# A change to a kernel

A Trainium2 kernel in Tile. Each change is traced through the code before it is run; then its result is given, and at the end why.

## The inputs

The reference program's inputs, by name, type and shape:

~~~text
L0_attn_inputs: float32 [8, 1024, 128]
L0_attn_ln_gamma: float32 [128]
L0_attn_ln_beta: float32 [128]
L0_attn_Wq: float32 [16, 16]
L0_attn_bq: float32 [16]
L0_attn_Wk: float32 [16, 16]
L0_attn_bk: float32 [16]
L0_attn_Wv: float32 [16, 16]
L0_attn_bv: float32 [16]
L0_attn_Wp: float32 [16, 16]
L0_attn_u_bias: float32 [8, 16]
L0_attn_v_bias: float32 [8, 16]
L0_attn_Wo: float32 [128, 128]
L0_attn_bo: float32 [128]
L0_ffn_Wr1: float32 [128, 64]
L0_ffn_br1: float32 [64]
L0_ffn_ln_scale: float32 [64]
L0_ffn_ln_bias: float32 [64]
L0_ffn_Wr2: float32 [64, 8]
L0_ffn_br2: float32 [8]
L0_ffn_W1: float32 [8, 128, 1024]
L0_ffn_b1: float32 [8, 1024]
L0_ffn_W2: float32 [8, 512, 128]
L0_ffn_b2: float32 [8, 128]
~~~

## The kernel

This version passes the check below. Parts that the changes do not touch are left out, as marked.

~~~python
import math
# ... lines 2 to 13 stand in the diff
PSUM = bass.MemoryType.PSUM
P = 128
NB, S, D = 8, 1024, 128
H, DH = 8, 16
HG = 4
NG = H // HG
NT = S // P
NTT = NB * NT
QB = 512
NQ = S // QB
TQ = QB // P
# ... lines 25 to 30 stand in the diff
C_SEL4, C_SELD, C_BM, C_ONE = 1280, 1284, 1288, 1296
C_END = 1297
def _constants():
    div = np.exp(np.arange(0, D, 2, dtype=np.float32) * np.float32(-math.log(10000.0) / D))
    w = div.astype(np.float64)
    cst = np.zeros((P, C_END))
    tab_c = np.ones((P, NG, S + 1))
    tab_s = np.zeros((P, NG, S + 1))
    tab_p = np.zeros((P, NG, S))
    pos = np.arange(S + 1, dtype=np.float64)
    for j in range(HG):
        r = 32 * j
        cst[r:r + DH, C_SEL4 + j] = 1.0
        cst[r + DH, C_SELD + j] = 1.0
        cst[r + DH:r + 32, C_ONE] = 1.0
    for h in range(H):
        g, j = divmod(h, HG)
        cst[DH * h:DH * h + DH, C_BM + h] = 1.0
        for d in range(DH):
            cst[DH * h + d, C_PPAD + 128 * g + 32 * j + d] = 1.0
        for f in range(DH // 2):
            wf = w[DH // 2 * h + f]
            a, b = DH * h + 2 * f, DH * h + 2 * f + 1
            ra, rb = 32 * j + DH + 2 * f, 32 * j + DH + 2 * f + 1
            for kind, delta in ((0, S - 1), (2, -1)):
                base = C_RPAD + 512 * g + 128 * kind
                c, s = math.cos(delta * wf), math.sin(delta * wf)
                cst[a, base + ra], cst[b, base + ra] = c, -s
                cst[a, base + rb], cst[b, base + rb] = s, c
                base += 128
                cst[a, base + rb], cst[b, base + rb] = c, -s
                cst[a, base + ra], cst[b, base + ra] = s, c
            tab_c[ra, g] = tab_c[rb, g] = np.cos(pos * wf)
            tab_s[ra, g] = np.sin(pos * wf)
            tab_s[rb, g] = -np.sin(pos * wf)
            tab_p[ra, g] = np.sin(pos[:S] * wf)
# ... lines 67 to 80 stand in the diff
    while live:
        for item in list(live):
            for _ in range(item[1]):
                try:
                    next(item[0])
                except StopIteration:
                    live.remove(item)
                    break
@with_exitstack
def kernel_body(ctx: ExitStack, tc: tile.TileContext, a: dict, out: bass.AP):
    nc = tc.nc
    x_v = a["inputs"].rearrange("b (n p) e -> p (b n) e", p=P)
    out_v = out.rearrange("b (n p) e -> p (b n) e", p=P)
    keep = ctx.enter_context(tc.tile_pool(name="keep", bufs=1))
    xall = keep.tile([P, NTT, D], F32, name="xall")
    for b in range(NB):
        nc.sync.dma_start(xall[:, b * NT:(b + 1) * NT, :], x_v[:, b * NT:(b + 1) * NT, :])
    ident = keep.tile([P, P], F32, name="ident")
# ... lines 99 to 112 stand in the diff
    r1 = keep.tile([P, NTT], F32, name="r1")
    def rsqrt(pool, r, var, eps, tag):
        v = pool.tile([P, NTT], F32, name=f"rv_{tag}", tag="rs_v")
        nc.vector.tensor_scalar(v, var, float(eps), None, ALU.add)
        s = pool.tile([P, NTT], F32, name=f"rs_{tag}", tag="rs_s")
        nc.scalar.activation(s, v, AF.Sqrt)
        nc.vector.reciprocal(r, s)
        nc.vector.tensor_tensor(s, r, r, ALU.mult)
        nc.vector.tensor_tensor(s, s, v, ALU.mult)
        nc.vector.tensor_scalar(s, s, -0.5, 1.5, ALU.mult, ALU.add)
        nc.vector.tensor_tensor(r, r, s, ALU.mult)
    def moments(pool, mv, src, n):
        st = pool.tile([P, 6], F32, name=f"st_{n}", tag="bnst")
        nc.vector.bn_stats(st, src)
        nc.vector.bn_aggr(mv[:, n, :], st)
    def col(mv, k):
        return mv[:, :, k:k + 1].rearrange("p n o -> p (n o)")
    with ExitStack() as at:
        acst = at.enter_context(tc.tile_pool(name="acst", bufs=1))
        ps_sc = at.enter_context(tc.tile_pool(name="ps_sc", bufs=2, space=PSUM))
        ps_ms = at.enter_context(tc.tile_pool(name="ps_ms", bufs=3, space=PSUM))
        ps_av = at.enter_context(tc.tile_pool(name="ps_av", bufs=1, space=PSUM))
        def wide(name):
            return ps_sc.tile([P, 2, QB], F32, name=name, tag="sc")
        def bank(name):
            return ps_ms.tile([P, QB], F32, name=name, tag="ms")
        cst = acst.tile([P, C_END], F32, name="cst")
        nc.scalar.dma_start(cst, a["cst"])
        tabc = acst.tile([P, NG, S + 1], F32, name="tabc")
        tabs = acst.tile([P, NG, S + 1], F32, name="tabs")
        tabp = acst.tile([P, NG, S], F32, name="tabp")
        gb = acst.tile([P, 2], F32, name="gb")
        sel4 = cst[:, C_SEL4:C_SEL4 + HG]
        seld = cst[:, C_SELD:C_SELD + HG]
        onecol = cst[:, C_ONE:C_ONE + 1]
        identb = acst.tile([P, P], BF16, name="identb")
        make_identity(nc, identb)
        def mask(name, width, base, chan, step):
            m = acst.tile([P, width], BF16, name=name)
            nc.gpsimd.memset(m, 0.0)
            nc.gpsimd.affine_select(out=m, in_=m, compare_op=ALU.is_ge, fill=BIG, base=base,
                                    pattern=[[step, width]], channel_multiplier=chan)
            return m
        mu = mask("mu", P + 1, -2, -1, 1)
        ml = mask("ml", P, 0, 1, -1)
        wq_p = [acst.tile([P, HG, 32], F32, name=f"wq_p{g}") for g in range(NG)]
        wk_p = [acst.tile([P, HG, 32], F32, name=f"wk_p{g}") for g in range(NG)]
        wv_p = [acst.tile([P, HG, 32], F32, name=f"wv_p{g}") for g in range(NG)]
        wo_p = [acst.tile([P, D], F32, name=f"wo_p{g}") for g in range(NG)]
        wc = [acst.tile([P, 4, P], F32, name=f"wc{g}") for g in range(NG)]
        bias = [acst.tile([P, 6], F32, name=f"bias{g}") for g in range(NG)]
        bv_bc = acst.tile([P, HG, 32], F32, name="bv_bc")
        with tc.tile_pool(name="setup", bufs=1) as sp:
            small = sp.tile([DH, 4, DH], F32, name="small")
            for i, n in enumerate(("Wq", "Wk", "Wv", "Wp")):
                nc.scalar.dma_start(small[:, i, :], a[n])
            sb = sp.tile([DH, 3], F32, name="sb")
            for i, n in enumerate(("bq", "bk", "bv")):
                nc.scalar.dma_start(sb[:, i:i + 1], a[n].rearrange("(p o) -> p o", o=1))
            rep = sp.tile([DH, P], F32, name="rep")
            nc.scalar.dma_start(rep, a["rep"])
            uv = sp.tile([P, 2], F32, name="uv")
            for i, n in enumerate(("u_bias", "v_bias")):
                nc.scalar.dma_start(uv[:, i:i + 1], a[n].rearrange("h (d o) -> (h d) o", o=1))
            for i, n in enumerate(("ln_gamma", "ln_beta")):
                nc.scalar.dma_start(gb[:, i:i + 1], a[n].rearrange("(p o) -> p o", o=1))
            row = sp.tile([1, DH + DR + NE], F32, name="row")
            nc.scalar.dma_start(row[:, 0:DH], a["bv"].rearrange("(o p) -> o p", o=1))
            nc.scalar.dma_start(row[:, DH:DH + DR], a["br1"].rearrange("(o p) -> o p", o=1))
            nc.scalar.dma_start(row[:, DH + DR:], a["br2"].rearrange("(o p) -> o p", o=1))
            for g in range(NG):
                nc.vector.memset(wo_p[g], 0.0)
                for j in range(HG):
                    h = HG * g + j
                    nc.scalar.dma_start(wo_p[g][32 * j:32 * j + DH, :], a["Wo"][DH * h:DH * h + DH, :])
# ... lines 188 to 205 stand in the diff
            rp = sp.tile([P, 67], F32, name="rp")
            nc.vector.tensor_copy(rp, pr[:, 0:67])
            pb = bank("pb")
            nc.tensor.matmul(pb[:, 0:DH + DR + NE], lhsT=ones[0:1, :], rhs=row, start=True, stop=True)
            nc.vector.tensor_copy(rows_bc, pb[:, 0:DH + DR + NE])
            nc.vector.memset(bv_bc, 1.0)
            nc.vector.tensor_copy(bv_bc[:, :, 0:DH], rows_bc[:, 0:DH].unsqueeze(1).to_broadcast([P, HG, DH]))
            def blocks(dst, i, h0, n):
                nc.vector.tensor_tensor(
                    dst,
                    rp[:, DH * i:DH * i + DH].unsqueeze(1).to_broadcast([P, n, DH]),
                    cst[:, C_BM + h0:C_BM + h0 + n].unsqueeze(2).to_broadcast([P, n, DH]),
                    ALU.mult,
                )
            for g in range(NG):
                for i, t in ((0, wq_p[g]), (1, wk_p[g]), (2, wv_p[g])):
                    nc.vector.memset(t, 0.0)
                    blocks(t[:, :, 0:DH], i, HG * g, HG)
            wq_b = sp.tile([P, H, DH], F32, name="wq_b")
            blocks(wq_b, 0, 0, H)
            wp_b = sp.tile([P, H, DH], F32, name="wp_b")
            blocks(wp_b, 3, 0, H)
            pt = bank("pt")
            nc.tensor.transpose(pt[:, 0:P], wq_b.rearrange("p h d -> p (h d)"), ident)
            wqT = sp.tile([P, P], F32, name="wqT")
            nc.vector.tensor_copy(wqT, pt[:, 0:P])
            bcol = sp.tile([P, 2], F32, name="bcol")
            nc.vector.tensor_tensor(bcol, uv, rp[:, 64:65].to_broadcast([P, 2]), ALU.add)
            for g in range(NG):
                ppad = cst[:, C_PPAD + P * g:C_PPAD + P * g + P]
                pg = bank(f"pg{g}")
                nc.tensor.matmul(pg, lhsT=wp_b.rearrange("p h d -> p (h d)"),
                                 rhs=cst[:, C_RPAD + 512 * g:C_RPAD + 512 * g + 512], start=True, stop=True)
                gm = sp.tile([P, 4, P], F32, name=f"gm{g}")
                nc.vector.tensor_copy(gm.rearrange("p k c -> p (k c)"), pg)
                pm = bank(f"pm{g}")
                nc.tensor.matmul(pm, lhsT=wqT, rhs=gm.rearrange("p k c -> p (k c)"), start=True, stop=True)
                nc.vector.tensor_copy(wc[g].rearrange("p k c -> p (k c)"), pm)
                nc.vector.tensor_tensor(wc[g][:, 0, :], wc[g][:, 0, :], wq_p[g].rearrange("p j c -> p (j c)"), ALU.add)
                pc = bank(f"pc{g}")
                for k in range(4):
                    nc.tensor.matmul(pc[:, k:k + 1], lhsT=gm[:, k, :], rhs=bcol[:, 1:2], start=True, stop=(k % 2 == 1))
                    if k % 2 == 0:
                        nc.tensor.matmul(pc[:, k:k + 1], lhsT=ppad, rhs=bcol[:, 0:1], start=False, stop=True)
# ... lines 250 to 260 stand in the diff
            r1b = sp.tile([P, NTT], F32, name="r1b")
            rsqrt(sp, r1, col(mv1, 1), 1e-5, "a")
            nc.vector.tensor_tensor(var2, r1, r1, ALU.mult)
            nc.vector.tensor_tensor(var2, var2, col(mv1, 1), ALU.mult)
            rsqrt(sp, r1b, var2, 1e-5, "b")
            nc.vector.tensor_tensor(r1, r1, r1b, ALU.mult)
        ap1 = at.enter_context(tc.tile_pool(name="ap1", bufs=1))
        ap2 = at.enter_context(tc.tile_pool(name="ap2", bufs=2))
        ap3 = at.enter_context(tc.tile_pool(name="ap3", bufs=3))
        def normed(pool, b, mean, r, name):
            sl = slice(b * NT, (b + 1) * NT)
            t = pool.tile([P, NT, D], F32, name=name, tag="xn")
            nc.gpsimd.tensor_tensor(t, xall[:, sl, :], mean[:, sl].unsqueeze(2).to_broadcast([P, NT, D]), ALU.subtract)
            nc.gpsimd.tensor_tensor(t, t, r[:, sl].unsqueeze(2).to_broadcast([P, NT, D]), ALU.mult)
            return t
        def prepare(b):
            xn = normed(ap1, b, col(mv1, 0), r1, f"xn{b}")
            pt = wide(f"xt{b}")
            flat = pt.rearrange("p c q -> p (c q)")
            for n in range(NT):
                nc.tensor.transpose(flat[:, n * P:(n + 1) * P], xn[:, n, :], ident)
            xt = ap2.tile([P, S + 1], F32, name=f"xT{b}", tag="xT")
            nc.scalar.activation(xt[:, 0:S], flat, AF.Identity, bias=gb[:, 1:2], scale=gb[:, 0:1])
            nc.gpsimd.memset(xt[:, S:S + 1], 0.0)
            return xt
        def flat(t):
            return t.rearrange("p j c -> p (j c)")
        def spread(src, name):
            nb = ap1.tile([P, QB], F32, name=f"nb_{name}", tag="nb")
            nc.vector.tensor_copy(nb.rearrange("p (n x) -> p n x", x=32), src.unsqueeze(2).to_broadcast([P, TQ * HG, 32]))
            ps = bank(name)
            for n in range(TQ):
                nc.tensor.transpose(ps[:, n * P:(n + 1) * P], nb[:, n * P:(n + 1) * P], ident)
            return ps
        def project(b, g, xt, s):
            u = f"{b}_{g}"
            ql = ap2.tile([P, S], F32, name=f"ql{u}", tag="ql")
            qu = ap2.tile([P, S], F32, name=f"qu{u}", tag="qu")
            ka = ap2.tile([P, S], F32, name=f"ka{u}", tag="ka")
            vt = ap2.tile([P, S + 1], F32, name=f"vt{u}", tag="vt")
            va = ap2.tile([P, NT, P], F32, name=f"va{u}", tag="va")
            bd = ap2.tile([P, NT, HG], F32, name=f"bd{u}", tag="bd")
            s.update(ql=ql, qu=qu, ka=ka, vt=vt, va=va, bd=bd)
            bs = bias[g]
            for hf in range(NQ):
                c0 = hf * QB
                for up, dst in ((0, ql), (1, qu)):
                    k, o = 2 * up, c0 + up
                    pq = wide(f"pq{u}_{hf}_{up}")
                    if up:
                        nc.tensor.matmul(pq[:, 0, :], lhsT=flat(wq_p[g]), rhs=xt[:, c0:c0 + QB], start=True, stop=False)
                    nc.tensor.matmul(pq[:, 0, :], lhsT=wc[g][:, k, :], rhs=xt[:, o:o + QB], start=not up, stop=True)
                    nc.tensor.matmul(pq[:, 1, :], lhsT=wc[g][:, k + 1, :], rhs=xt[:, o:o + QB], start=True, stop=True)
                    t1 = ap1.tile([P, QB], F32, name=f"t1{u}_{hf}_{up}", tag="t1")
                    t2 = ap1.tile([P, QB], F32, name=f"t2{u}_{hf}_{up}", tag="t2")
                    nc.vector.scalar_tensor_tensor(t1, pq[:, 0, :], bs[:, k:k + 1], tabc[:, g, o:o + QB], ALU.add, ALU.mult)
                    nc.vector.scalar_tensor_tensor(t2, pq[:, 1, :], bs[:, k + 1:k + 2], tabs[:, g, o:o + QB], ALU.add, ALU.mult)
                    nc.gpsimd.tensor_tensor(dst[:, c0:c0 + QB], t1, t2, ALU.add)
                    yield
                pk = wide(f"pk{u}_{hf}")
                nc.tensor.matmul(pk[:, 0, :], lhsT=flat(wk_p[g]), rhs=xt[:, c0:c0 + QB], start=True, stop=True)
                nc.tensor.matmul(pk[:, 1, :], lhsT=flat(wv_p[g]), rhs=xt[:, c0:c0 + QB], start=True, stop=True)
                nc.vector.scalar_tensor_tensor(ka[:, c0:c0 + QB], pk[:, 0, :], bs[:, 4:5], tabp[:, g, c0:c0 + QB], ALU.add, ALU.add)
                nc.scalar.activation(vt[:, c0:c0 + QB], pk[:, 1, :], AF.Identity, bias=bs[:, 5:6])
                yield
            nc.gpsimd.memset(vt[:, S:S + 1], 0.0)
            pd = ap1.tile([P, S], F32, name=f"pd{u}", tag="pd")
            nc.gpsimd.tensor_tensor(pd[:, 0:S - 1], ql[:, 0:S - 1], ka[:, 1:S], ALU.mult)
            nc.gpsimd.memset(pd[:, S - 1:S], BIG)
            pv = wide(f"pv{u}").rearrange("p c (n x) -> p (c n) x", x=P)
            for n in range(NT):
                nc.tensor.matmul(pv[:, n, :], lhsT=xt[:, n * P:(n + 1) * P], rhs=flat(wv_p[g]), start=True, stop=True)
            nc.vector.tensor_tensor(va, pv, flat(bv_bc).unsqueeze(1).to_broadcast([P, NT, P]), ALU.add)
            yield
            pb_ = bank(f"pb{u}")
            for n in range(NT):
                nc.tensor.matmul(pb_[:, n * HG:(n + 1) * HG], lhsT=pd[:, n * P:(n + 1) * P], rhs=sel4, start=True, stop=True)
            nc.vector.tensor_copy(flat(bd), pb_[:, 0:NT * HG])
            yield
        def attend(b, g, s):
            u = f"{b}_{g}"
            ql, qu, ka, vt, va, bd = (s[k] for k in ("ql", "qu", "ka", "vt", "va", "bd"))
            neg = ap2.tile([P, NT, HG], F32, name=f"neg{u}", tag="neg")
            avs = {}
            def score(qt, j):
                r, qc = slice(32 * j, 32 * j + 32), slice(qt * P, qt * P + P)
                dg = bank(f"dg{u}_{qt}_{j}")[:, 0:P]
                t = wide(f"sc{u}_{qt}_{j}")
                above = []
                for c in range(NQ):
# ... lines 351 to 359 left out
                    if hi > lo:
                        above.append((c, lo, hi, k0 + lo - qt * P))
# ... lines 362 to 366 left out
                mx = ap3.tile([P, 3], F32, name=f"mx{u}_{qt}_{j}", tag="mx")
                nc.vector.tensor_reduce(mx[:, 0:1], dg, AX.X, ALU.max)
                nc.vector.tensor_reduce(mx[:, 1:2], tf, AX.X, ALU.max)
                nc.vector.tensor_copy(mx[:, 2:3], bd[:, qt, j:j + 1])
                nm = neg[:, qt, j:j + 1]
                nc.vector.tensor_reduce(nm, mx, AX.X, ALU.max, negate=True)
                et = ap3.tile([P, S], F32, name=f"et{u}_{qt}_{j}", tag="et")
                ed = ap3.tile([P, P], F32, name=f"ed{u}_{qt}_{j}", tag="ed")
                nc.scalar.activation(ed, dg, AF.Exp, bias=nm)
                nc.scalar.activation(et, tf, AF.Exp, bias=nm)
                nc.gpsimd.tensor_tensor(et[:, qc], et[:, qc], ed, ALU.add)
                return qt, j, et
            def turn(qt, j, et):
                eT = ap3.tile([P, NT, P], F32, name=f"eT{u}_{qt}_{j}", tag="eT")
                for c in range(NQ):
                    ps = bank(f"tp{u}_{qt}_{j}_{c}")
                    for n in range(TQ):
                        k = c * QB + n * P
                        nc.tensor.transpose(ps[:, n * P:(n + 1) * P], et[:, k:k + P], ident)
                    dst = eT[:, c * TQ:(c + 1) * TQ, :].rearrange("p n q -> p (n q)")
                    if c == 0:
                        nc.scalar.copy(dst, ps)
# ... lines 389 to 391 left out
            def weigh(qt, j, eT):
                q, n = divmod(qt, TQ)
                if (n, j) == (0, 0):
                    avs[q] = ps_av.tile([P, QB], F32, name=f"av{u}_{q}", tag="av")
                o = avs[q][32 * j:32 * j + 32, n * P:(n + 1) * P]
                for kt in range(NT):
                    nc.tensor.matmul(o, lhsT=va[:, kt, 32 * j:32 * j + 32], rhs=eT[:, kt, :],
                                     start=(kt == 0), stop=(kt == NT - 1))
                return q if (n, j) == (TQ - 1, HG - 1) else None
            def close(q):
                q0, t0 = q * QB, q * TQ
                eb = ap2.tile([P, TQ * HG], F32, name=f"eb{u}_{q}", tag="eb")
                nc.vector.tensor_tensor(eb, flat(bd[:, t0:t0 + TQ, :]), flat(neg[:, t0:t0 + TQ, :]), ALU.add)
                nc.scalar.activation(eb, eb, AF.Exp)
                ctxt = ap2.tile([P, QB], F32, name=f"cx{u}_{q}", tag="cx")
                nc.vector.tensor_tensor(ctxt, spread(eb, f"sb{u}_{q}"), vt[:, q0 + 1:q0 + 1 + QB], ALU.mult)
                nc.vector.tensor_tensor(ctxt, avs[q], ctxt, ALU.add)
                yield
                pn = bank(f"pn{u}_{q}")
                for n in range(TQ):
                    nc.tensor.matmul(pn[:, n * HG:(n + 1) * HG], lhsT=ctxt[:, n * P:(n + 1) * P], rhs=seld, start=True, stop=True)
                rd = ap2.tile([P, TQ * HG], F32, name=f"rd{u}_{q}", tag="rd")
                nc.vector.reciprocal(rd, pn[:, 0:TQ * HG])
                yield
                nc.vector.tensor_tensor(ctxt, ctxt, spread(rd, f"sr{u}_{q}"), ALU.mult)
                yield
                po = bank(f"po{u}_{q}").rearrange("p (n e) -> p n e", e=D)
                for n in range(TQ):
                    nc.tensor.matmul(po[:, n, :], lhsT=ctxt[:, n * P:(n + 1) * P], rhs=wo_p[g], start=True, stop=True)
                t0 = b * NT + q * TQ
                nc.vector.tensor_tensor(xall[:, t0:t0 + TQ, :], po, xall[:, t0:t0 + TQ, :], ALU.add)
                if g == NG - 1:
                    for n in range(t0, t0 + TQ):
                        moments(ap3, mv2, xall[:, n, :], n)
                yield
            scored, turned, closing = [], [], []
            steps = [(qt, j) for qt in range(NT) for j in range(HG)]
            for i in range(len(steps) + 3):
                if i < len(steps):
                    scored.append(score(*steps[i]))
                if i >= 3:
                    q = weigh(*turned.pop(0))
                    if q is not None:
                        closing.append(close(q))
                if 2 <= i < len(steps) + 2:
                    turned.append(turn(*scored.pop(0)))
                if closing and next(closing[0], 0) == 0:
                    closing.pop(0)
                yield
            for c in closing:
                for _ in c:
                    yield
        units = [(b, g) for b in range(NB) for g in range(NG)]
        xts = {0: prepare(0)}
        state = {n: {} for n in units}
        _interleave((project(0, 0, xts[0], state[0, 0]), 1))
        for i, (b, g) in enumerate(units):
            work = [(attend(b, g, state[b, g]), 4)]
            if i + 1 < len(units):
                nb_, ng = units[i + 1]
                if nb_ not in xts:
                    xts[nb_] = prepare(nb_)
# ... lines 454 to 485 stand in the diff
        rh = rk.tile([P, NTT], F32, name="rh")
        rsqrt(rk, rh, col(mvh, 1), 1e-6, "d")
        lg = rk.tile([P, NTT, NE], F32, name="lg")
        for b in range(NB):
            sl = slice(b * NT, (b + 1) * NT)
            hb = hs[:, sl, :]
            nc.gpsimd.tensor_tensor(hb, hb, col(mvh, 0)[:, sl].unsqueeze(2).to_broadcast([P, NT, DR]), ALU.subtract)
            nc.gpsimd.tensor_tensor(hb, hb, rh[:, sl].unsqueeze(2).to_broadcast([P, NT, DR]), ALU.mult)
            pt = ps_w.tile([P, S], F32, name=f"ht{b}", tag="w")
            for n in range(NT):
                nc.tensor.transpose(pt[0:DR, n * P:(n + 1) * P], hs[:, b * NT + n, :], ident)
            hT = r2p.tile([DR, S], F32, name=f"hT{b}", tag="hT")
            nc.scalar.activation(hT, pt[0:DR, :], AF.Gelu_apprx_tanh, bias=lns[:, 1:2], scale=lns[:, 0:1])
            pl = ps_n.tile([P, NT, NE], F32, name=f"pl{b}", tag="n")
            for n in range(NT):
                nc.tensor.matmul(pl[:, n, :], lhsT=hT[:, n * P:(n + 1) * P], rhs=wr2_sb, start=True, stop=True)
            nc.vector.tensor_tensor(lg[:, sl, :], pl, rows_bc[:, DH + DR:].unsqueeze(1).to_broadcast([P, NT, NE]), ALU.add)
        def over(t):
            return t.unsqueeze(2).to_broadcast([P, NTT, NE])
# ... lines 505 to 515 stand in the diff
        def first(sel, src, m):
            nc.vector.tensor_reduce(m, src, AX.X, ALU.max)
            nc.vector.tensor_tensor(tt, src, over(m), ALU.is_equal)
# ... lines 519 to 585 stand in the diff
    import concourse.bacc as bacc
# ... lines 587 to 592 stand in the diff
        arrays[f"in_{n}"] = v
        aps[n] = nc.dram_tensor(f"in_{n}", v.shape, mybir.dt.from_np(v.dtype), kind="ExternalInput").ap()
    out = nc.dram_tensor("out_0", (NB, S, D), F32, kind="ExternalOutput").ap()
    with tile.TileContext(nc) as tc:
        kernel_body(tc, aps, out)
    r = run_bass_kernel_spmd(nc, [arrays], core_ids=[0])
    return r.results[0]["out_0"]
~~~

## The check

Each version is built for the chip and then run in the instruction-level simulator with its race detector on. The run must end, and the outputs must be finite and agree with the reference within bounds. A version can fail by a data race, a semaphore race, a deadlock, NaN or inf, wrong values, a read of memory that it has not written, or a refusal by the build. The simulator fills memory that was never written with NaN and refuses most reads of bytes that still belong to an earlier tile. Tile gives a tile its slot at its first write; tiles of one tag take their slots in the order in which the code first writes them, while other ready work may be reordered; a deadlock over slots is found when the kernel is built. The race detector takes semaphore waits and drains, with what follows from them, as order. Queue order serves between TensorE's matmuls and transposes, except in the row-tile case below; on another engine it does not order a compute instruction's write after an earlier compute instruction's read, whatever the distance. It also counts as data races, when nothing orders them, two engines on one PSUM bank and 32-partition quadrant, reads included; two matmuls from different row tiles of one tiling mode into one bank and quadrant; and two Pool instructions in which different Q7 cores both read or both write the same 16 partitions, the cores being counted from each operand's start partition. A wait on an engine's compute instruction covers its earlier compute instructions. Most reads of SBUF or PSUM bytes last written under another tensor's name are refused, padding included.

## Change 1, to the kernel above

~~~diff
--- before.py
+++ after.py
@@ -2,12 +2,14 @@
 from contextlib import ExitStack
 import numpy as np
 import concourse.bass as bass
+import concourse.bass_types as bass_types
 import concourse.tile as tile
 from concourse import mybir
 from concourse.masks import make_identity
 from concourse._compat import with_exitstack
 F32 = mybir.dt.float32
 BF16 = mybir.dt.bfloat16
+I32 = mybir.dt.int32
 AF = mybir.ActivationFunctionType
 ALU = mybir.AluOpType
 AX = mybir.AxisListType
@@ -25,6 +27,13 @@
 NE, FF = 8, 512
 NFC = FF // P
 DR = 64
+BT = 256
+HB = BT // P
+NPAIR = 2 * NB * S
+NBLK = NPAIR // BT + NE - 1
+REG = NB * S
+XW = D + 2
+WW = 2 * FF + NFC * D + 2 * NFC + 1
 SCALE = 1.0 / math.sqrt(D)
 BIG = -1.0e30
 C_PPAD, C_RPAD = 0, 256
@@ -67,14 +76,11 @@
             tab_p[rb, g] = np.cos(pos[:S] * wf)
     tab_c *= SCALE
     tab_s *= SCALE
-    sel8 = np.zeros((NE, NE, P))
-    for e in range(NE):
-        sel8[e, e] = 1.0
     rep = np.zeros((DH, P))
     for h in range(H):
         rep[np.arange(DH), DH * h + np.arange(DH)] = 1.0
     rev = np.tile(NE - np.arange(NE), (P, 1))
-    out = {"cst": cst, "tab_c": tab_c, "tab_s": tab_s, "tab_p": tab_p, "sel8": sel8, "rep": rep, "rev": rev}
+    out = {"cst": cst, "tab_c": tab_c, "tab_s": tab_s, "tab_p": tab_p, "lt": np.triu(np.ones((P, P)), 1), "rep": rep, "rev": rev}
     return {k: np.ascontiguousarray(v, dtype=np.float32) for k, v in out.items()}
 def _interleave(*gens):
     live = list(gens)
@@ -99,14 +105,11 @@
     make_identity(nc, ident)
     ones = keep.tile([P, P], F32, name="ones")
     nc.gpsimd.memset(ones, 1.0)
-    w1_sb = keep.tile([P, NE, 2 * FF], F32, name="w1_sb")
     wr1_sb = keep.tile([P, DR], F32, name="wr1_sb")
     wr2_sb = keep.tile([DR, NE], F32, name="wr2_sb")
     lns = keep.tile([DR, 2], F32, name="lns")
-    sel8 = keep.tile([NE, NE, P], F32, name="sel8")
+    lt = keep.tile([P, P], F32, name="lt")
     rev = keep.tile([P, NE], F32, name="rev")
-    b1T = keep.tile([P, NE, 2 * NFC], F32, name="b1T")
-    b2T = keep.tile([P, NE], F32, name="b2T")
     rows_bc = keep.tile([P, DH + DR + NE], F32, name="rows_bc")
     mv1 = keep.tile([P, NTT, 2], F32, name="mv1")
     mv2 = keep.tile([P, NTT, 2], F32, name="mv2")
@@ -188,18 +191,12 @@
             nc.scalar.dma_start(wo_p[0][DH:DH + 1, :], a["bo"].rearrange("(o p) -> o p", o=1))
             for t, n in ((tabc, "tab_c"), (tabs, "tab_s"), (tabp, "tab_p")):
                 nc.scalar.dma_start(t, a[n])
-            b1r = sp.tile([NE * 2 * NFC, P], F32, name="b1r")
-            nc.gpsimd.dma_start(b1r, a["b1"].rearrange("e (c f) -> (e c) f", f=P))
-            b2r = sp.tile([NE, P], F32, name="b2r")
-            nc.gpsimd.dma_start(b2r, a["b2"])
             nc.gpsimd.dma_start(wr1_sb, a["Wr1"])
             nc.gpsimd.dma_start(wr2_sb, a["Wr2"])
             for i, n in enumerate(("ln_scale", "ln_bias")):
                 nc.gpsimd.dma_start(lns[:, i:i + 1], a[n].rearrange("(p o) -> p o", o=1))
-            nc.gpsimd.dma_start(sel8, a["sel8"])
+            nc.gpsimd.dma_start(lt, a["lt"])
             nc.gpsimd.dma_start(rev, a["rev"])
-            for e in range(NE):
-                nc.gpsimd.dma_start(w1_sb[:, e, :], a["W1"][e])
             pr = bank("pr")
             nc.tensor.matmul(pr[:, 0:64], lhsT=rep, rhs=small.rearrange("p w d -> p (w d)"), start=True, stop=True)
             nc.tensor.matmul(pr[:, 64:67], lhsT=rep, rhs=sb, start=True, stop=True)
@@ -250,11 +247,6 @@
                 nc.tensor.matmul(pc[:, 4:6], lhsT=ppad, rhs=rp[:, 65:67], start=True, stop=True)
                 nc.vector.tensor_copy(bias[g], pc[:, 0:6])
                 nc.vector.tensor_tensor(bias[g][:, 5:6], bias[g][:, 5:6], onecol, ALU.add)
-            pt1 = bank("pt1")
-            nc.tensor.transpose(pt1[:, 0:64], b1r, ident[0:64, 0:64])
-            nc.tensor.transpose(pt1[:, 64:64 + NE], b2r, ident[0:NE, 0:NE])
-            nc.vector.tensor_copy(b1T.rearrange("p e c -> p (e c)"), pt1[:, 0:64])
-            nc.vector.tensor_copy(b2T, pt1[:, 64:64 + NE])
             for n in range(NTT):
                 moments(sp, mv1, xall[:, n, :], n)
             var2 = sp.tile([P, NTT], F32, name="var2")
@@ -454,32 +446,50 @@
                 work.append((project(nb_, ng, xts[nb_], state[nb_, ng]), 1))
             _interleave(*work)
     fp = ctx.enter_context(tc.tile_pool(name="fp", bufs=1))
-    w2_sb = fp.tile([P, NE, NFC, D], F32, name="w2_sb")
-    for e in range(NE):
-        nc.sync.dma_start(w2_sb[:, e, :, :], a["W2"][e].rearrange("(c f) d -> f c d", f=P))
-    xlT = fp.tile([P, NTT * P], F32, name="xlT")
-    maskT = fp.tile([NE, NTT * P], F32, name="maskT")
+    dram = ctx.enter_context(tc.tile_pool(name="dram", bufs=1, space=bass.MemoryType.DRAM))
+    xs = dram.tile([NE * REG + P, XW], F32, name="xs")
+    ys = dram.tile([NPAIR + P, D], F32, name="ys")
+    xs_v = bass_types.dram_disjoint_views(xs, 2 * NTT)
+    ys_v = bass_types.dram_disjoint_views(ys, NBLK * HB)
+    widx = fp.tile([P, NBLK], I32, name="widx")
+    xidx = fp.tile([P, NBLK, HB], I32, name="xidx")
     with ExitStack() as ro:
         rk = ro.enter_context(tc.tile_pool(name="rk", bufs=1))
         r2p = ro.enter_context(tc.tile_pool(name="r2p", bufs=2))
         ps_w = ro.enter_context(tc.tile_pool(name="ps_w", bufs=2, space=PSUM))
         ps_n = ro.enter_context(tc.tile_pool(name="ps_n", bufs=2, space=PSUM))
+        rows = rk.tile([P, NTT, 2, XW], F32, name="rows")
+        dsts = rk.tile([P, NTT, 2], I32, name="dsts")
+        nc.gpsimd.iota(dsts, pattern=[[P, NTT], [NB * S, 2]], base=0, channel_multiplier=1)
+        nc.vector.tensor_copy(rows[:, :, :, D + 1:XW].bitcast(I32), dsts.unsqueeze(3))
+        spare = rk.tile([P, XW], F32, name="spare")
+        nc.gpsimd.memset(spare, 0.0)
+        nc.gpsimd.iota(spare[:, D + 1:XW].bitcast(I32), pattern=[[0, 1]], base=NPAIR, channel_multiplier=1)
+        nc.sync.dma_start(xs[NE * REG:NE * REG + P, :], spare)
+        ltb = rk.tile([P, P], BF16, name="ltb")
+        nc.vector.tensor_copy(ltb, lt)
+        onesb = rk.tile([P, P], BF16, name="onesb")
+        nc.gpsimd.memset(onesb, 1.0)
+        offs = rk.tile([P, NE], F32, name="offs")
+        nc.gpsimd.iota(offs, pattern=[[REG, NE]], base=0, channel_multiplier=0, allow_small_or_imprecise_dtypes=True)
         r2 = rk.tile([P, NTT], F32, name="r2")
         rsqrt(rk, r2, col(mv2, 1), 1e-5, "c")
         hs = rk.tile([P, NTT, DR], F32, name="hs")
         mvh = rk.tile([P, NTT, 2], F32, name="mvh")
         for b in range(NB):
             sl = slice(b * NT, (b + 1) * NT)
-            xn = r2p.tile([P, NT, D], F32, name=f"yn{b}", tag="yn")
+            xn = rows[:, sl, 0, 0:D]
             nc.gpsimd.tensor_tensor(xn, xall[:, sl, :], col(mv2, 0)[:, sl].unsqueeze(2).to_broadcast([P, NT, D]), ALU.subtract)
             nc.gpsimd.tensor_tensor(xn, xn, r2[:, sl].unsqueeze(2).to_broadcast([P, NT, D]), ALU.mult)
+            nc.vector.tensor_copy(rows[:, sl, 1, 0:D], xn)
             pt = ps_w.tile([P, S], F32, name=f"yt{b}", tag="w")
             for n in range(NT):
-                nc.tensor.transpose(pt[:, n * P:(n + 1) * P], xn[:, n, :], ident)
-            nc.scalar.copy(xlT[:, b * S:(b + 1) * S], pt)
+                nc.tensor.transpose(pt[:, n * P:(n + 1) * P], rows[:, b * NT + n, 0, 0:D], ident)
+            xlT = r2p.tile([P, S], F32, name=f"xlT{b}", tag="xlT")
+            nc.scalar.copy(xlT, pt)
             ph = ps_n.tile([P, NT, DR], F32, name=f"ph{b}", tag="n")
             for n in range(NT):
-                nc.tensor.matmul(ph[:, n, :], lhsT=xlT[:, b * S + n * P:b * S + (n + 1) * P], rhs=wr1_sb, start=True, stop=True)
+                nc.tensor.matmul(ph[:, n, :], lhsT=xlT[:, n * P:(n + 1) * P], rhs=wr1_sb, start=True, stop=True)
             nc.vector.tensor_tensor(hs[:, sl, :], ph, rows_bc[:, DH:DH + DR].unsqueeze(1).to_broadcast([P, NT, DR]), ALU.add)
             for n in range(b * NT, (b + 1) * NT):
                 moments(r2p, mvh, hs[:, n, :], n)
@@ -505,11 +515,9 @@
         revb = rev.unsqueeze(1).to_broadcast([P, NTT, NE])
         ex = rk.tile([P, NTT, NE], F32, name="ex")
         tt = rk.tile([P, NTT, NE], F32, name="tt")
-        s1 = rk.tile([P, NTT, NE], F32, name="s1")
-        s2 = rk.tile([P, NTT, NE], F32, name="s2")
+        ss = [rk.tile([P, NTT, NE], F32, name=f"s{k}") for k in range(2)]
         top = rk.tile([P, NTT], F32, name="top")
-        m1 = rk.tile([P, NTT], F32, name="m1")
-        m2 = rk.tile([P, NTT], F32, name="m2")
+        ms = [rk.tile([P, NTT], F32, name=f"m{k}") for k in range(2)]
         nc.vector.tensor_reduce(top, lg, AX.X, ALU.max)
         nc.vector.tensor_tensor(lg, lg, over(top), ALU.subtract)
         nc.scalar.activation(ex, lg, AF.Exp)
@@ -519,67 +527,176 @@
             nc.vector.tensor_tensor(tt, tt, revb, ALU.mult)
             nc.vector.tensor_reduce(top, tt, AX.X, ALU.max)
             nc.vector.tensor_tensor(sel, tt, over(top), ALU.is_equal)
-        first(s1, ex, m1)
-        nc.vector.scalar_tensor_tensor(lg, s1, -4.0, ex, ALU.mult, ALU.add)
-        first(s2, lg, m2)
-        nc.vector.tensor_tensor(s1, s1, s2, ALU.add)
-        nc.vector.tensor_tensor(s1, s1, ex, ALU.mult)
-        nc.vector.tensor_tensor(m1, m1, m2, ALU.add)
-        nc.vector.reciprocal(m2, m1)
-        nc.vector.tensor_tensor(s1, s1, over(m2), ALU.mult)
+        first(ss[0], ex, ms[0])
+        nc.vector.scalar_tensor_tensor(lg, ss[0], -4.0, ex, ALU.mult, ALU.add)
+        first(ss[1], lg, ms[1])
+        sel = rk.tile([P, NTT + 1, NE], BF16, name="sel")
+        nc.vector.tensor_tensor(sel[:, 0:NTT, :], ss[0], ss[1], ALU.add)
+        nc.vector.memset(sel[:, NTT:NTT + 1, :], 0.0)
+        nc.vector.tensor_tensor(top, ms[0], ms[1], ALU.add)
+        nc.vector.reciprocal(top, top)
+        for k in range(2):
+            nc.vector.tensor_tensor(rows[:, :, k, D:D + 1], ms[k].unsqueeze(2), top.unsqueeze(2), ALU.mult)
+        slot = rk.tile([P, NTT, 2], I32, name="slot")
         for b in range(NB):
-            pt = ps_w.tile([P, S], F32, name=f"mt{b}", tag="w")
+            b0 = b * NT
+            pr = ps_n.tile([P, NT + 1, NE], F32, name=f"rank{b}", tag="n")
+            nc.tensor.matmul(pr[:, 0:NT, :], lhsT=ltb, rhs=sel[:, b0:b0 + NT, :], start=True, stop=False)
+            nc.tensor.matmul(pr[:, NT, :], lhsT=ltb, rhs=sel[:, NTT, :], start=False, stop=False)
             for n in range(NT):
-                nc.tensor.transpose(pt[0:NE, n * P:(n + 1) * P], s1[:, b * NT + n, :], ident)
-            nc.vector.tensor_copy(maskT[:, b * S:(b + 1) * S], pt[0:NE, :])
+                nc.tensor.matmul(pr[:, n + 1:NT + 1, :], lhsT=onesb,
+                                 rhs=sel[:, b0 + n:b0 + n + 1, :].to_broadcast([P, NT - n, NE]),
+                                 start=False, stop=(n == NT - 1))
+            pos = r2p.tile([P, NT + 1, NE], F32, name=f"pos{b}", tag="pos")
+            nc.vector.tensor_tensor(pos, pr, offs.unsqueeze(1).to_broadcast([P, NT + 1, NE]), ALU.add)
+            nc.vector.tensor_copy(offs, pos[:, NT, :])
+            for k in range(2):
+                at_ = r2p.tile([P, NT, NE], F32, name=f"at{b}_{k}", tag="at")
+                nc.vector.tensor_tensor(at_, pos[:, 0:NT, :], ss[k][:, b0:b0 + NT, :], ALU.mult)
+                af = r2p.tile([P, NT], F32, name=f"af{b}_{k}", tag="af")
+                nc.vector.tensor_reduce(af, at_, AX.X, ALU.add)
+                nc.vector.tensor_copy(slot[:, b0:b0 + NT, k], af)
+            for n in range(b0, b0 + NT):
+                for k in range(2):
+                    nc.gpsimd.indirect_dma_start(
+                        xs_v[2 * n + k], bass.IndirectOffsetOnAxis(ap=slot[:, n, k:k + 1], axis=0),
+                        rows[:, n, k, :], None)
+        def tab(pattern, name, base=0, chan=0):
+            t = rk.tile([P] + [c for _, c in pattern], F32, name=name)
+            nc.gpsimd.iota(t, pattern=pattern, base=base, channel_multiplier=chan, allow_small_or_imprecise_dtypes=True)
+            return t
+        KB = REG // BT
+        steps = tab([[0, NE], [BT, KB]], "steps")
+        eid = tab([[REG, NE]], "eid")
+        inrow = tab([[0, NBLK], [P, HB]], "inrow", 0, 1)
+        part = tab([[1, 1]], "part", 0, 1)
+        bi = tab([[1, NBLK], [0, NE]], "bi")
+        ee = tab([[0, NBLK], [1, NE]], "ee")
+        cnt = rk.tile([P, NE], F32, name="cnt")
+        nc.vector.tensor_tensor(cnt, offs, eid, ALU.subtract)
+        tk = rk.tile([P, NE, KB], F32, name="tk")
+        nc.vector.tensor_tensor(tk, cnt.unsqueeze(2).to_broadcast([P, NE, KB]), steps, ALU.is_gt)
+        nblk = rk.tile([P, NE], F32, name="nblk")
+        nc.vector.tensor_reduce(nblk, tk, AX.X, ALU.add)
+        ends = rk.tile([P, NE], F32, name="ends")
+        nc.vector.tensor_copy(ends[:, 0:1], nblk[:, 0:1])
+        for e in range(1, NE):
+            nc.vector.tensor_tensor(ends[:, e:e + 1], ends[:, e - 1:e], nblk[:, e:e + 1], ALU.add)
+        done = rk.tile([P, NBLK, NE], F32, name="done")
+        tmp = rk.tile([P, NBLK, NE], F32, name="tmp")
+        eb_ = rk.tile([P, NBLK], F32, name="eb_")
+        kb = rk.tile([P, NBLK], F32, name="kb")
+        cb = rk.tile([P, NBLK], F32, name="cb")
+        def wide_(t):
+            return t.unsqueeze(1).to_broadcast([P, NBLK, NE])
+        nc.vector.tensor_tensor(done, wide_(ends), bi, ALU.is_le)
+        nc.vector.tensor_reduce(eb_, done, AX.X, ALU.add)
+        nc.vector.tensor_tensor(done, done, wide_(nblk), ALU.mult)
+        nc.vector.tensor_reduce(kb, done, AX.X, ALU.add)
+        nc.vector.tensor_tensor(kb, bi[:, :, 0], kb, ALU.subtract)
+        nc.vector.tensor_tensor(tmp, eb_.unsqueeze(2).to_broadcast([P, NBLK, NE]), ee, ALU.is_equal)
+        nc.vector.tensor_tensor(tmp, tmp, wide_(cnt), ALU.mult)
+        nc.vector.tensor_reduce(cb, tmp, AX.X, ALU.add)
+        nc.vector.tensor_scalar(kb, kb, float(BT), None, ALU.mult)
+        rel = rk.tile([P, NBLK, HB], F32, name="rel")
+        ok = rk.tile([P, NBLK, HB], F32, name="ok")
+        def halves(t):
+            return t.unsqueeze(2).to_broadcast([P, NBLK, HB])
+        nc.vector.tensor_tensor(rel, inrow, halves(kb), ALU.add)
+        nc.vector.tensor_tensor(ok, rel, halves(cb), ALU.is_lt)
+        nc.vector.tensor_scalar(cb, eb_, float(REG), part, ALU.mult, ALU.subtract)
+        nc.vector.tensor_tensor(rel, rel, halves(cb), ALU.add)
+        nc.vector.tensor_scalar(rel, rel, float(-NE * REG), None, ALU.add)
+        nc.vector.tensor_tensor(rel, rel, ok, ALU.mult)
+        nc.vector.tensor_scalar(rel, rel, part, float(NE * REG), ALU.add, ALU.add)
+        nc.vector.tensor_copy(xidx, rel)
+        nc.vector.tensor_scalar(eb_, eb_, float(NE - 1), float(P), ALU.min, ALU.mult)
+        nc.vector.tensor_scalar(widx, eb_, part, None, ALU.add)
+    wp = ctx.enter_context(tc.tile_pool(name="wp", bufs=3))
     f2 = ctx.enter_context(tc.tile_pool(name="f2", bufs=2))
     f3 = ctx.enter_context(tc.tile_pool(name="f3", bufs=3))
     ps_h = ctx.enter_context(tc.tile_pool(name="ps_h", bufs=4, space=PSUM))
+    ps_x = ctx.enter_context(tc.tile_pool(name="ps_x", bufs=1, space=PSUM))
     ps_y = ctx.enter_context(tc.tile_pool(name="ps_y", bufs=2, space=PSUM))
-    ps_m = ctx.enter_context(tc.tile_pool(name="ps_m", bufs=2, space=PSUM))
-    TB = 512
-    NTB = NTT * P // TB
-    accs = {}
-    def finish(t, e, gt):
-        mb = ps_m.tile([P, TB], F32, name=f"mb{t}_{e}", tag="m")
-        nc.tensor.matmul(mb, lhsT=sel8[:, e, :], rhs=maskT[:, t * TB:(t + 1) * TB], start=True, stop=True)
-        ms = f2.tile([P, TB], F32, name=f"ms{t}_{e}", tag="ms")
-        nc.scalar.copy(ms, mb)
-        y = ps_y.tile([P, TB], F32, name=f"y{t}_{e}", tag="y")
+    ps_t = ctx.enter_context(tc.tile_pool(name="ps_t", bufs=1, space=PSUM))
+    def fetch(i):
+        wb = wp.tile([P, WW], F32, name=f"wb{i}", tag="wb")
+        nc.gpsimd.indirect_dma_start(wb, None, a["wx"], bass.IndirectOffsetOnAxis(ap=widx[:, i:i + 1], axis=0))
+        xb = wp.tile([P, HB, XW], F32, name=f"xb{i}", tag="xb")
+        for k in range(HB):
+            nc.gpsimd.indirect_dma_start(xb[:, k, :], None, xs, bass.IndirectOffsetOnAxis(ap=xidx[:, i, k:k + 1], axis=0))
+        return wb, xb
+    def turn_in(i, xb):
+        pt = ps_x.tile([P, BT], F32, name=f"xp{i}", tag="x")
+        for k in range(HB):
+            nc.tensor.transpose(pt[:, k * P:(k + 1) * P], xb[:, k, 0:D], ident)
+        xt = f2.tile([P, BT], F32, name=f"xt{i}", tag="xt")
+        nc.vector.tensor_copy(xt, pt)
+        return xt
+    W2_0, B1_0 = 2 * FF, 2 * FF + NFC * D
+    B2_0 = B1_0 + 2 * NFC
+    def hidden(i, wb, xt):
+        gt = f2.tile([P, NFC, BT], F32, name=f"gt{i}", tag="gt")
         for c in range(NFC):
-            nc.tensor.matmul(y, lhsT=w2_sb[:, e, c, :], rhs=gt[:, c, :], start=(c == 0), stop=(c == NFC - 1))
-        if e == 0:
-            accs[t] = f2.tile([P, TB], F32, name=f"acc{t}", tag="acc")
-            nc.vector.scalar_tensor_tensor(accs[t], y, b2T[:, e:e + 1], ms, ALU.add, ALU.mult)
-        else:
-            ty = f2.tile([P, TB], F32, name=f"ty{t}_{e}", tag="ty")
-            nc.vector.scalar_tensor_tensor(ty, y, b2T[:, e:e + 1], ms, ALU.add, ALU.mult)
-            nc.gpsimd.tensor_tensor(accs[t], accs[t], ty, ALU.add)
-        if e == NE - 1:
-            po = ps_m.tile([P, TB], F32, name=f"fo{t}", tag="m")
-            for n in range(TB // P):
-                nc.tensor.transpose(po[:, n * P:(n + 1) * P], accs[t][:, n * P:(n + 1) * P], ident)
-            ot = f2.tile([P, TB // P, D], F32, name=f"ot{t}", tag="ot")
-            sl = slice(t * (TB // P), (t + 1) * (TB // P))
-            nc.vector.tensor_tensor(ot, po.rearrange("p (n e) -> p n e", e=D), xall[:, sl, :], ALU.add)
-            nc.sync.dma_start(out_v[:, sl, :], ot)
-    waiting = None
-    for t in range(NTB):
-        xb = xlT[:, t * TB:(t + 1) * TB]
-        for e in range(NE):
-            gt = f2.tile([P, NFC, TB], F32, name=f"gt{t}_{e}", tag="gt")
-            for c in range(NFC):
-                p2 = ps_h.tile([P, TB], F32, name=f"p2{t}_{e}_{c}", tag="h")
-                nc.tensor.matmul(p2, lhsT=w1_sb[:, e, FF + c * P:FF + (c + 1) * P], rhs=xb, start=True, stop=True)
-                p1 = ps_h.tile([P, TB], F32, name=f"p1{t}_{e}_{c}", tag="h")
-                nc.tensor.matmul(p1, lhsT=w1_sb[:, e, c * P:(c + 1) * P], rhs=xb, start=True, stop=True)
-                gl = f3.tile([P, TB], F32, name=f"gl{t}_{e}_{c}", tag="gl")
-                nc.scalar.activation(gl, p2, AF.Gelu_apprx_tanh, bias=b1T[:, e, NFC + c:NFC + c + 1])
-                nc.vector.scalar_tensor_tensor(gt[:, c, :], p1, b1T[:, e, c:c + 1], gl, ALU.add, ALU.mult)
-            if waiting is not None:
-                finish(*waiting)
-            waiting = (t, e, gt)
-    finish(*waiting)
+            ph = ps_h.tile([P, 2, BT], F32, name=f"h{i}_{c}", tag="h")
+            nc.tensor.matmul(ph[:, 1, :], lhsT=wb[:, FF + c * P:FF + (c + 1) * P], rhs=xt, start=True, stop=True)
+            nc.tensor.matmul(ph[:, 0, :], lhsT=wb[:, c * P:(c + 1) * P], rhs=xt, start=True, stop=True)
+            gl = f3.tile([P, BT], F32, name=f"gl{i}_{c}", tag="gl")
+            nc.scalar.activation(gl, ph[:, 1, :], AF.Gelu_apprx_tanh, bias=wb[:, B1_0 + NFC + c:B1_0 + NFC + c + 1])
+            nc.vector.scalar_tensor_tensor(gt[:, c, :], ph[:, 0, :], wb[:, B1_0 + c:B1_0 + c + 1], gl, ALU.add, ALU.mult)
+        return gt
+    def result(i, wb, xb, gt):
+        y = ps_y.tile([P, BT], F32, name=f"y{i}", tag="y")
+        for c in range(NFC):
+            nc.tensor.matmul(y, lhsT=wb[:, W2_0 + c * D:W2_0 + (c + 1) * D], rhs=gt[:, c, :], start=(c == 0), stop=(c == NFC - 1))
+        yb = f2.tile([P, BT], F32, name=f"yb{i}", tag="yb")
+        nc.scalar.activation(yb, y, AF.Identity, bias=wb[:, B2_0:B2_0 + 1])
+        return i, xb, yb
+    def send(i, xb, yb):
+        pt = ps_t.tile([P, HB, D], F32, name=f"yp{i}", tag="t")
+        for k in range(HB):
+            nc.tensor.transpose(pt[:, k, :], yb[:, k * P:(k + 1) * P], ident)
+        yo = f3.tile([P, HB, D], F32, name=f"yo{i}", tag="yo")
+        nc.vector.tensor_tensor(yo, pt, xb[:, :, D:D + 1].to_broadcast([P, HB, D]), ALU.mult)
+        for k in range(HB):
+            nc.gpsimd.indirect_dma_start(
+                ys_v[HB * i + k], bass.IndirectOffsetOnAxis(ap=xb[:, k, D + 1:XW].bitcast(I32), axis=0),
+                yo[:, k, :], None)
+    got = {i: fetch(i) for i in range(2)}
+    xts = {0: turn_in(0, got[0][1])}
+    gts, ybs = {}, {}
+    for i in range(NBLK + 2):
+        if i < NBLK:
+            gts[i] = hidden(i, got[i][0], xts.pop(i))
+            if i + 1 < NBLK:
+                xts[i + 1] = turn_in(i + 1, got[i + 1][1])
+        if 1 <= i <= NBLK:
+            ybs[i - 1] = result(i - 1, *got.pop(i - 1), gts.pop(i - 1))
+        if 2 <= i:
+            send(*ybs.pop(i - 2))
+        if i + 2 < NBLK:
+            got[i + 2] = fetch(i + 2)
+    fin = ctx.enter_context(tc.tile_pool(name="fin", bufs=2))
+    for b in range(NB):
+        sl = slice(b * NT, (b + 1) * NT)
+        yk = []
+        for k in range(2):
+            t = fin.tile([P, NT, D], F32, name=f"yk{b}_{k}", tag=f"yk{k}")
+            r0 = k * NB * S + b * S
+            (nc.sync, nc.scalar)[k].dma_start(t, ys[r0:r0 + S, :].rearrange("(n p) e -> p n e", p=P))
+            yk.append(t)
+        nc.gpsimd.tensor_tensor(yk[0], yk[0], xall[:, sl, :], ALU.add)
+        nc.vector.tensor_tensor(yk[1], yk[1], yk[0], ALU.add)
+        nc.sync.dma_start(out_v[:, sl, :], yk[1])
+def _expert_rows(w1, w2, b1, b2):
+    w1, w2, b1, b2 = (np.asarray(v, np.float32) for v in (w1, w2, b1, b2))
+    parts = [
+        w1,
+        w2.reshape(NE, NFC, P, D).transpose(0, 2, 1, 3).reshape(NE, P, NFC * D),
+        b1.reshape(NE, 2 * NFC, P).transpose(0, 2, 1),
+        b2[:, :, None],
+    ]
+    return np.concatenate(parts, axis=2).reshape(NE * P, WW)
 _ATTN = ["inputs", "ln_gamma", "ln_beta", "Wq", "bq", "Wk", "bk", "Wv", "bv", "Wp", "u_bias", "v_bias", "Wo", "bo"]
 _FFN = ["Wr1", "br1", "ln_scale", "ln_bias", "Wr2", "br2", "W1", "b1", "W2", "b2"]
 def kernel(**inputs):
@@ -587,6 +704,7 @@
     from concourse.bass_utils import run_bass_kernel_spmd
     nc = bacc.Bacc("TRN2", target_bir_lowering=False, num_devices=1)
     given = {n: inputs[f"L0_attn_{n}"] for n in _ATTN} | {n: inputs[f"L0_ffn_{n}"] for n in _FFN} | _constants()
+    given["wx"] = _expert_rows(*(given.pop(n) for n in ("W1", "W2", "b1", "b2")))
     arrays, aps = {}, {}
     for n, v in given.items():
         v = np.ascontiguousarray(v)
~~~

### Trace

1. The diff, hunk by hunk.
 - Header: `bass_types`, `I32`, and BT=256, HB=2, NPAIR=16384, NBLK=64+7=71, REG=8192, XW=130, WW=1024+512+8+1=1545.
 - Constants: `sel8` leaves, `lt` (strict upper triangle) enters.
 - `keep`: `w1_sb`, `sel8`, `b1T`, `b2T` leave, `lt` enters.
 - Setup: the loads and the `pt1` transposes leave.
 - Router: DRAM tiles `xs`, `ys` with views; `widx`, `xidx`; `rows` replaces `yn`; `xlT` becomes per batch.
 - Ranking: `sel`, group `rank{b}` in tag n, `slot`, 128 scatters, then the block tables.
 - Experts: gathers `wb`, `xb`, pools `wp`, `ps_x`, `ps_t`, scatters to `ys`, and a final sum.
 - Host: `_expert_rows` builds `wx`.

2. Removed names. `w1_sb`, `b1T`, `b2T`, `sel8`, `w2_sb` and `maskT` have no reader in the printed new code. `given.pop` evaluates W1, W2, b1, b2 in that order, matching the signature. `ones` keeps its reader in `pb`. Closed.

3. PSUM space. Router: `ps_w` is 2 x 2 banks and `ps_n` 2 x 1, giving 6. Experts: `ps_h` 4 (`[P, 2, 256]` fp32 is 2 KiB), `ps_x` 1, `ps_y` 2, `ps_t` 1, giving 8. The router pools end with `ro`. It fits exactly.

4. SBUF. `rows` is 64·2·130·4 = 66560 bytes, `hs` 16384, the remaining `rk` tiles about 30 KiB, `r2p` about 18 KiB, and `keep` about 36 KiB. The sum is near 165 KiB against about 208. The expert stage is smaller: `wp` takes 3·(6180+1040) bytes.

5. Does the rank group accumulate correctly? The first matmul, `start=True`, writes columns 0..63 and clears the bank's bits. The second, on `pr[:, NT, :]`, has `start=False` and meets clear bits in columns 64..71, so it overwrites with zeros. Trip n=0 adds onto columns 8..71, n=4 onto 40..71, n=7 onto 64..71. All bits there are set, so they add, as the Trainium skill's "PSUM — Partial Sum Buffer" describes. `lhsT=ltb` with lt[p,q]=1 for p<q counts earlier partitions. Column NT ends as the batch total. 0/1 in bf16 with fp32 sums is exact.

6. Could the second matmul pass the first, as their columns are disjoint? Then the clear would come later and n=0 would overwrite zeros with its own sum, while n=1 onward would add. Since the second matmul writes only zeros, that overwrite leaves the same value. On the values alone the order of these two does not matter, provided the first precedes n=0, and those two overlap in columns 8..63; in this kernel both write one bank of one tile, where Tile gives TensorE instructions queue order.

7. Slots. `offs` starts at 8192e. `pos*ss[k]` has one nonzero per row, so `af` is 8192e+rank, at most 65535, exact in fp32. The two experts of a token differ because `-4.0` removes the first choice. An expert receives at most 8192 rows, so regions never overlap and the `xs` scatters are disjoint in fact.

8. Gates. `ms[0]` and `ms[1]` are the two chosen values of `ex`; `top` becomes 1/(m0+m1). `first` clobbers `top` earlier, but it is rewritten by the add. The old form `s1*ex/(m1+m2)` gives the same weights.

9. Every column of `rows` before the scatters: 0:D from the Pool subtract and multiply (k=0) and the Vector copy (k=1), D from the gate product, D+1 from `dsts` at the start. `dsts` is 128n+8192k+p, at most 16383, copied int32 to int32. The float view is a denormal, which only DMA moves.

10. Block tables. nblk is ceil(cnt/256): cnt=0 gives 0, cnt=257 gives 2, cnt=8192 gives 32. The sum is at most floor((16384+8·255)/256) = 71 = NBLK. For block i, `done` marks ends<=i, `eb_` is the expert, `kb` the block within it. Valid row: rel + 8192·eb - p - 65536, then + p + 65536, equals rel + 8192·eb. Invalid row: 65536+p, the spare row. A block after the last has eb=8, cb=0, so ok=0 and widx = 7·128+p, in bounds. The largest `xidx` is 65663, inside NE*REG+P rows.

11. Who writes the gathered bytes? Valid rows come from step 7; spare rows from `dma_start(xs[NE*REG:...], spare)`, with memset then iota covering all 130 columns. No unwritten row is indexed. The reads go through `xs` and the scatters through `xs_v`. Whether the parent's read waits for every view rests on `dram_disjoint_views`, whose body is not printed. Its name says disjoint among views, and 16512 rows do not divide by 142, so it cannot be cutting rows into equal parts.

12. Expert matmuls. `wb` columns: W1 0..1023, W2 1024..1535, b1 1536..1543, b2 1544. `w2` is transposed to (e, f, c, d), so `lhsT` is [f, d]. `ph[:, 1, :]` and `ph[:, 0, :]` both start in one bank; the second clear only drops bits, as neither accumulates. The ScalarE read and VectorE read of that bank are ordered through `gl`, and both follow the matmuls.

13. Slots of `xb`, bufs=3. At i=1 `fetch(3)` needs the slot of xb0, yet `send(0)` reads xb0 at i=2, later in code. Cycle? send(0) needs yb0 (result(0), i=1), tag t (bufs 1, first use), yo (first use). None waits for xb3. At i=10, fetch(12) needs xb9, freed by send(9) at i=11, which needs yb9 from i=10, and tag t from send(8). turn_in(12) waits on xb12 but writes only tags x and xt, which send does not use. hidden(11) and result(10) use tiles already fetched. As other ready work may pass a write that waits for a slot, there is no cycle. wb12 needs wb9, whose last reader result(9) stands earlier. At i=68 fetch(70) is the last. The cost is overlap, not a hang.

14. Scatters to `ys`. Valid rows land on unique k·8192+token. Padding rows carry NPAIR+p. Within one scatter these differ by partition, satisfying the unique-index rule of "DMA: Bandwidth & Descriptors". Across scatters they repeat: a block with over 128 paddings sends both halves to ys[16384+p], and different blocks do so too. The views call these disjoint, so nothing printed orders them, and one queue gives no write order. The values are y·0 = 0 and no read touches rows from 16384 up, so results do not depend on it. Whether the detector goes by declared views or by actual indexed rows is not shown. This remains the open risk.

15. Final stage. `ys[r0:r0+S, :]` with `(n p) e` matches token = 128n+p. All 16384 rows are written once. The Pool add then Vector add use SBUF tiles starting at partition 0. Tag yk0 and yk1 have two slots each. Clean.

16. Operand legality. Pool touches only SBUF; indirect DMAs are issued from `nc.gpsimd`; index APs are [P,1] int32; `part` is one fp32 value per partition. Transposes are fp32 to fp32. PSUM inputs on VectorE are one per instruction. Nothing refuses.

17. Weighing. No certain fault. The riskiest new access is the repeated dump row in `ys_v[HB * i + k]`; it closes only by the declaration `dram_disjoint_views(ys, NBLK * HB)`, while `ys[r0:r0+S, :]` never reads those rows. The `xb` rotation comes next and closes on step 13. The forecast is a pass, with a data race on the dump rows as the leading alternative.

Verdict before the run: it passes the check (chance of passing: 69 in 100).

### Result

The version failed with a data race.

~~~text
RaceCondition: Single-core race (core 0)
WRITE(ys_23014) without proper synchronization with prior op WRITE(ys_23014) that updates DMASW0_49 to 384, but this WRITE only waited on DMASW0_49 >= 368. Both are SDMA packets (numbered per (queue, engine) ring, over the whole run, in the order their producers registered them): prior is packet #184 on SWDGE queue 0 (qPoolDynamic) engine 5; current is packet #185 on SWDGE queue 0 (qPoolDynamic) engine 5: same ring (engine 5), but no packet from #184 up to (not including) #185 carries DMB or WB, and a bit on the later packet itself orders nothing before it. Remedy: DMB or WB on the earlier pac [cut]
Prior Instruction I-24949 :  PL DMACopy wait:S[DVE_49]>=3644 out=[dt.float32@ys_23014_set:[[128, 16512], [1, 128]]] in=[dt.float32@yo8_24945_set:[[256, 128], [1, 128]], dt.int32@xb8_24721_set+129:[[260, 128], [1, 1]], R[Pool_last_index_24947]] queue=qPoolDynamic mode=Copy oob_is_err=True cce_op=AluOpType.bypass single_packet=False ant_dge_precooked=False  update:S[DMASW0_49]+=16
Current Instruction I-24952 :  PL DMACopy out=[dt.float32@ys_23014_set:[[128, 16512], [1, 128]]] in=[dt.float32@yo8_24945_set+128:[[256, 128], [1, 128]], dt.int32@xb8_24721_set+259:[[260, 128], [1, 1]], R[Pool_last_index_24950]] queue=qPoolDynamic mode=Copy oob_is_err=True cce_op=AluOpType.bypass single_packet=False ant_dge_precooked=False  update:S[DMASW1_49]+=16
~~~

## Trying a fix

Step 14 found it. In the message yo8's halves, I-24949 and I-24952, both put padding on `ys` rows 16384+p; the current write waited for DMASW0_49 >= 368, not 384. Each padding row needs its own dump row per (i, k); adding that offset in `send` keeps the scatters free of waits.

~~~diff
--- before.py
+++ after.py
@@ -449,9 +449,10 @@
     dram = ctx.enter_context(tc.tile_pool(name="dram", bufs=1, space=bass.MemoryType.DRAM))
     xs = dram.tile([NE * REG + P, XW], F32, name="xs")
-    ys = dram.tile([NPAIR + P, D], F32, name="ys")
+    ys = dram.tile([NPAIR + NBLK * HB * P, D], F32, name="ys")
     xs_v = bass_types.dram_disjoint_views(xs, 2 * NTT)
     ys_v = bass_types.dram_disjoint_views(ys, NBLK * HB)
     widx = fp.tile([P, NBLK], I32, name="widx")
     xidx = fp.tile([P, NBLK, HB], I32, name="xidx")
+    didx = fp.tile([P, NBLK, HB], I32, name="didx")
     with ExitStack() as ro:
         rk = ro.enter_context(tc.tile_pool(name="rk", bufs=1))
@@ -611,4 +612,8 @@
         nc.vector.tensor_scalar(rel, rel, part, float(NE * REG), ALU.add, ALU.add)
         nc.vector.tensor_copy(xidx, rel)
+        dump = tab([[HB * P, NBLK], [P, HB]], "dump")
+        nc.vector.tensor_tensor(ok, dump, ok, ALU.mult)
+        nc.vector.tensor_tensor(ok, dump, ok, ALU.subtract)
+        nc.vector.tensor_copy(didx, ok)
         nc.vector.tensor_scalar(eb_, eb_, float(NE - 1), float(P), ALU.min, ALU.mult)
         nc.vector.tensor_scalar(widx, eb_, part, None, ALU.add)
@@ -657,9 +662,11 @@
         for k in range(HB):
             nc.tensor.transpose(pt[:, k, :], yb[:, k * P:(k + 1) * P], ident)
+        di = f3.tile([P, HB, 1], I32, name=f"di{i}", tag="di")
+        nc.vector.tensor_tensor(di, xb[:, :, D + 1:XW].bitcast(I32), didx[:, i, :].unsqueeze(2), ALU.add)
         yo = f3.tile([P, HB, D], F32, name=f"yo{i}", tag="yo")
         nc.vector.tensor_tensor(yo, pt, xb[:, :, D:D + 1].to_broadcast([P, HB, D]), ALU.mult)
         for k in range(HB):
             nc.gpsimd.indirect_dma_start(
-                ys_v[HB * i + k], bass.IndirectOffsetOnAxis(ap=xb[:, k, D + 1:XW].bitcast(I32), axis=0),
+                ys_v[HB * i + k], bass.IndirectOffsetOnAxis(ap=di[:, k, :], axis=0),
                 yo[:, k, :], None)
     got = {i: fetch(i) for i in range(2)}
~~~

Padding now goes to 16384 + 128(2i+k) + p, at most 34559, the last row of the enlarged `ys`; valid rows add zero and stay unique. All sums are exact in fp32. The new tiles `didx`, `dump` and `di` take under 1.2 KiB per partition. The remaining risks are the int32 add on VectorE and the final reads of `ys`, which must wait for all 142 views. The same view scheme already carried the `xs` gathers, so a pass is likely. Chance of passing: 85 in 100.

The patched version passed the check.

The message names two writes into `ys` but prints no row numbers; that they meet on the rows 16384+p follows from the code, where all valid rows are unique. The run confirms that separate dump rows end the race and that `ys` then reads back right; the patched version was not run on a chip. The patch cures the fault. It costs 18048 more `ys` rows and a Vector add before each block's scatters. "free of waits" is too wide: the message shows the first scatter waiting on `S[DVE_49]>=3644`; the patch only adds no wait between scatters.

## Why change 1 failed

The deciding rule is in the message: a write by a later packet of one ring is not ordered after an earlier packet's write where no wait or drain shows the earlier DMA complete and no packet from the earlier one up to the later one carries a barrier bit. The Trainium skill's "DMA: Bandwidth & Descriptors" agrees. Before the change each `ot` went to its own slice of `out_v`.

On a chip the output would be unharmed (not run): both writes carry finite y times a zero gate, and the final loop reads rows 0 to 16383 only.

The trace in hindsight. Step 14 found the place, then left it at "Whether the detector goes by declared views or by actual indexed rows is not shown". Step 17 let the declaration close it. A declaration creates no wait, and the check counts unordered writes to the same memory whatever values they carry. The arithmetic in step 14 already refuted the promise of disjoint targets.

Step 14 also says nothing printed orders different blocks. That is too wide: `yo` has three slots, so the write of `yo` in block i+3 waits for the scatters of block i. The rotation of `yo` gives no such order to blocks one or two apart, nor to the halves of one block.

Step 11 argued from 16512 rows and 142 views, which are figures of `ys`, about reads of `xs`. There 65664 rows over 128 views give exactly 513, so that argument proves nothing for `xs`.

To carry over. When indirect scatters are declared disjoint, compute the target row of every entry, padding included: a dump row that depends only on the partition repeats between scatters. Where no wait orders those scatters, zero data or an unread row does not remove the reported race.
